# A change to a kernel

A Trainium2 kernel in raw Bass. Each change is traced through the code before it is run; then its result is given, and at the end why.

## The inputs

From the reference program:

~~~python
kernel_name = 'mk_gnn_resnorm_d4_gnn_r8_f1b6bf'
~~~

The reference program's inputs, by name, type and shape:

~~~text
x: float32 [6250, 128]
src: int32 [100000]
dst: int32 [100000]
edge_attr_128: float32 [100000, 128]
L0_gnn_w1: float32 [128, 128]
L0_gnn_b1: float32 [128]
L0_gnn_we: float32 [128, 128]
L0_gnn_be: float32 [128]
L0_gnn_eps: float32 []
L0_gnn_gn_weight: float32 [128]
L0_gnn_gn_bias: float32 [128]
L0_gnn_gn_mean_scale: float32 [128]
L1_gnn_W_w: float32 [128, 128]
L1_gnn_W_b: float32 [128]
L1_gnn_a_w: float32 [256, 1]
L1_gnn_a_b: float32 [1]
L2_gnn_Wq: float32 [128, 128]
L2_gnn_bq: float32 [128]
L2_gnn_Wk: float32 [128, 128]
L2_gnn_bk: float32 [128]
L2_gnn_Wv: float32 [128, 128]
L2_gnn_bv: float32 [128]
L3_gnn_re_w1: float32 [384, 256]
L3_gnn_re_b1: float32 [256]
L3_gnn_re_w2: float32 [256, 128]
L3_gnn_re_b2: float32 [128]
L3_gnn_oe_w1: float32 [128, 256]
L3_gnn_oe_b1: float32 [256]
L3_gnn_oe_w2: float32 [256, 128]
L3_gnn_oe_b2: float32 [128]
L3_gnn_ea_w1: float32 [256, 256]
L3_gnn_ea_b1: float32 [256]
L3_gnn_ea_w2: float32 [256, 128]
L3_gnn_ea_b2: float32 [128]
~~~

## The kernel

This version passes the check below. Parts that the changes do not touch are left out, as marked.

~~~python
from contextlib import ExitStack
import numpy as np
import concourse.bass as bass
from concourse import mybir
from concourse.alu_op_type import AluOpType as ALU
F32 = mybir.dt.float32
BF16 = mybir.dt.bfloat16
I32 = mybir.dt.int32
ACT = mybir.ActivationFunctionType
AX = mybir.AxisListType
P = 128
N, E, D = 6250, 100000, 128
HID = 256
# ... lines 14 to 17 left out
ET = (E + P - 1) // P
EP = ET * P
PAD_NODE = RT * P - 1
G = 4
GROUPS = 4
U = G * GROUPS
ITERS = 2 * -(-(ET + RT - 1) // (2 * U))
RING = 64
TILE_GROUPS = -(-ET // G)
# ... lines 27 to 29 left out
SB = -(-(STEPS + U) // P)
ST = SB * P
PAIR = 2
SLOTS = 10
SORTED = PAIR * ((EP + RT * (PAIR * P - 1)) // (PAIR * P))
SORTED = SLOTS * G * -(-SORTED // (SLOTS * G))
ROW = D + 2
KEPT = 2 * G * HID // D
# ... lines 38 to 60 left out
def staggered(per, *stages):
    def fixed(turns):
        for t in turns:
            for stage, lag, count in stages:
                if 0 <= t - lag < count:
                    stage(*divmod(t - lag, per))
    fixed(range(max(lag + count for _, lag, count in stages)))
# ... lines 68 to 77 left out
def phase_tables(nc, k, table0, table, agg):
    with ExitStack() as c:
        sb = lambda n, s, d: c.enter_context(nc.sbuf_tensor(n, s, d))
        sem = semaphores(nc, c, "t_")
# ... lines 82 to 107 left out
        loaded, spread, rows, gathered = sem("loaded"), sem("spread"), sem("rows"), k.gathered
# ... lines 109 to 117 left out
        of_bank = lambda b, n: k.psum[:, b, 0:n * D].rearrange("p (t d) -> p t d", d=D)
        with nc.Block() as block:
# ... lines 120 to 283 left out
            def _(pe):
                pe.wait_ge(rows, 1)
                for n in range(2):
                    for b, (first, past) in enumerate(((0, 512), (512, ET))):
                        mm = pe.matmul(k.psum[:, 2 * n + b, 0:past - first], k.ones[0:1, :], pair[0:1, n, first:past],
                                       start=True, stop=True)
                mm.then_inc(spread, 1)
                def multiply(g):
# ... lines 292 to 295 left out
                    for q in range(n):
                        mm = pe.matmul(k.psum[:, 6 + g % 2, q * D:(q + 1) * D], tile_t[:, g % 2, q, :],
# ... lines 298 to 300 left out
                for g, (at, n) in enumerate(quads):
                    if g >= 2:
                        pe.wait_ge(x_copied, g - 1)
                    for q in range(n):
                        mm = pe.transpose(k.psum[:, 4 + g % 2, q * P:(q + 1) * P], k.X[:, at + q, :], k.ident[:])
# ... lines 306 to 310 left out
                for j in range(SB):
# ... lines 312 to 314 left out
                    pe.transpose(k.psum[:, 2 * (j % 2) + 1, 0:P], srcf[:, j, :], k.ident[:]).then_inc(turned, 1)
class Linear:
    def __init__(self, nc, k, sem, name, X, W, cols, bias, OUT, turned_x, tiles, norm, scale=1.0, per=4, shared=None,
                 on_scalar=0):
        self.nc, self.k, self.X, self.W, self.bias, self.OUT = nc, k, X, W, bias, OUT
        self.turned_x, self.norm, self.scale, self.cols, self.shared = turned_x, norm, scale, cols, shared
# ... lines 321 to 328 left out
        self.turned, self.copied, self.product, self.moved, self.added, self.stored = (
            sem(name + n) for n in ("_turned", "_copied", "_product", "_moved", "_added", "_stored"))
    def bank(self, n, at):
        return 2 + self.banks * (n % self.ring) + at // self.fit
    def wait_sums(self, eng, n):
        if n < self.on_scalar:
            eng.wait_ge(self.moved, n + 1)
        else:
            eng.wait_ge(self.added, n - self.on_scalar + 1)
    def tensor(self, pe):
        first = self.shared
        def turn(n):
# ... lines 341 to 346 left out
            for q in range(t):
                mm = pe.transpose(self.k.psum[:, n % 2, q * P:(q + 1) * P], self.X[:, at + q, :], self.k.ident[:])
            mm.then_inc(self.turned, 1)
        def multiply(n):
# ... lines 351 to 357 left out
            for q in range(t):
                mm = pe.matmul(self.k.psum[:, self.bank(n, q), (q % self.fit) * self.cols:(q % self.fit + 1) * self.cols],
                               self.turned_x[:, at + q, :], self.W, start=True, stop=True)
            mm.then_inc(self.product, 1)
# ... lines 362 to 372 left out
    def scalar_moves(self, a, upto):
        for n in range(self.scalar_sums, min(upto, self.on_scalar)):
            first, t = self.chunks[n]
            a.wait_ge(self.product, n + 1)
# ... lines 377 to 382 left out
    def vector(self, v, upto=NT):
        for n in range(self.sums, min(upto, self.count)):
            first, t = self.chunks[n]
            v.wait_ge(self.product, n + 1)
# ... lines 387 to 395 left out
            ins.then_inc(self.added, 1)
            self.sums = n + 1
    def store(self, sp, table):
        for n, (at, t) in enumerate(self.chunks):
            self.wait_sums(sp, n)
            sp.dma_start(table[:, at:at + t, :], self.OUT[:, at:at + t, :]).then_inc(self.stored, 16)
# ... lines 402 to 408 left out
class Norm:
    ROOM = 10 * NT
    def __init__(self, nc, c, sem, name, cuts, on_vector, room=None):
        self.nc, self.cuts, self.on_vector = nc, cuts, on_vector
        if room is None:
            room = c.enter_context(nc.sbuf_tensor(name + "norm", [P, self.ROOM], F32))[:]
# ... lines 415 to 461 left out
        for at, t in linear.chunks:
# ... lines 463 to 483 left out
        for n, (at, t) in enumerate(linear.chunks):
# ... lines 485 to 495 left out
        linear.scalar_copies(a, linear.count)
        linear.scalar_moves(a, linear.count)
def phase_conv_edges(nc, k, table, agg, room):
    with ExitStack() as c:
        sb = lambda n, s, d: c.enter_context(nc.sbuf_tensor("c0_" + n, s, d))
        sem = semaphores(nc, c, "c0_")
        idx = sb("idx", [P, 2, U], I32)
# ... lines 503 to 508 stand in the diff
        ea_free, row_free, idx_ready, pool_turn = sem("ea_free"), sem("row_free"), sem("idx_ready"), sem("pool_turn")
        product, summed, msg_ready, oh_ready, spread, added = (
            sem(n) for n in ("product", "summed", "msg_ready", "oh_ready", "spread", "added"))
        same_high = sb("same_high", [P, SB, P], BF16)
        matched, counted, marked = sem("matched"), sem("counted"), sem("marked")
# ... lines 514 to 520 stand in the diff
            def _(sp):
                def load(i, j):
# ... lines 523 to 529 stand in the diff
                    if j % GROUPS == 0:
                        g.wait_ge(idx_ready, TURNS * i + j // GROUPS + 1)
                    g.wait_ge(row_free, PER * i + j + 1)
                    g.sem_inc(pool_turn, 1)
                    for q in range(G):
                        u = G * (j % GROUPS) + q
                        g.indirect_dma_start(out=rows[:, u, :], out_offset=None, in_=table,
                                             in_offset=bass.IndirectOffsetOnAxis(ap=idx[:, j // GROUPS % 2, u:u + 1], axis=0)
                                             ).then_inc(row_in[u], 16)
                staggered(PER, (gather, 0, TILE_GROUPS))
            @block.tensor
# ... lines 541 to 555 stand in the diff
                def sum_into_nodes(i, j):
                    n = PER * i + j
                    if j % GROUPS == 0:
                        regs["slot"] = load_steps(nc, pe, k.slot, n * G, RING - 1)
                    pe.wait_ge(msg_ready, min(n + 1, TILE_GROUPS) if isinstance(n, int) else n + 1)
                    pe.wait_ge(summed, min(n + 4, TILE_GROUPS + 2) if isinstance(n, int) else n + 4)
# ... lines 562 to 577 stand in the diff
                v.sem_inc(row_free, GROUPS)
                v.sem_inc(added, 2 * G)
                v.memset(k.count[:, :, CYCLES:NT], 0.0)
                for n in range(2):
                    v.tensor_copy(idx[:, n, :], k.tile_idx[:, n * U:(n + 1) * U]).then_inc(idx_ready, 1)
                rel, hi, live = k.rel_cols[:], k.hi_cols, oh[:].rearrange("p a q d -> p (a q d)")[:, 0:ST]
                v.tensor_scalar(live, rel, 0.0, None, ALU.is_ge).then_inc(marked, 1)
                v.wait_ge(marked, 1)
                v.scalar_tensor_tensor(out=live, in0=rel, scalar=float(P), in1=live, op0=ALU.is_lt, op1=ALU.mult).then_inc(marked, 1)
                v.wait_ge(marked, 2)
                v.scalar_tensor_tensor(out=hi, in0=hi, scalar=1.0, in1=live, op0=ALU.add, op1=ALU.mult).then_inc(marked, 1)
# ... lines 589 to 595 stand in the diff
                                        ALU.is_equal).then_inc(matched, 1)
                def count_high(i, j):
                    if j % GROUPS == 2:
                        n = TURNS * i + j // GROUPS
                        v.wait_ge(matched, n + 1)
                        v.tensor_reduce(k.count[:, :, bass.ds(n, 1)], same_high[:], AX.X, ALU.add).then_inc(counted, 1)
                def one_hot(i, j):
                    n = PER * i + j
                    v.wait_ge(spread, n + 1)
                    v.tensor_tensor(oh[:, j % 2], lane.unsqueeze(1).to_broadcast([P, G, P]),
                                    k.rel_cols[:, bass.ds(n * G, G)].unsqueeze(2).to_broadcast([P, G, P]),
                                    ALU.is_equal).then_inc(oh_ready, 1)
                def message(i, j):
                    n = PER * i + j
# ... lines 610 to 617 stand in the diff
                def next_idx(i, j):
                    n = TURNS * i + j // GROUPS + 2
                    if j % GROUPS == GROUPS - 1 and not (isinstance(n, int) and n >= CYCLES):
                        v.tensor_copy(idx[:, j // GROUPS % 2, :], k.tile_idx[:, bass.ds(n * U, U)]).then_inc(idx_ready, 1)
                regs = {}
                def add_sums(i, j):
                    n = PER * i + j
                    if j % GROUPS == 0:
                        regs["node"] = load_steps(nc, v, k.ek[1], n * G, RT - 1)
                    v.wait_ge(spread, n + 3)
                    for q in range(G):
# ... lines 629 to 635 stand in the diff
class Order:
    def __init__(self, nc, k, c, sem, room):
        self.nc, self.k = nc, k
        at = [0]
        def take(shape, kind=F32):
            n = int(np.prod(shape[1:]))
            a = room[0:shape[0], at[0]:at[0] + n]
            at[0] += n
            a = a if kind == F32 else a.bitcast(kind)
            return a.rearrange("p (a b) -> p a b", a=shape[1]) if len(shape) == 3 else a
        self.count16 = c.enter_context(nc.sbuf_tensor("o_count16", [P, SB, NT], BF16))
# ... lines 647 to 650 left out
        self.node, self.nought = take([P, SB]), take([P, NT])
# ... lines 652 to 655 left out
        self.cast, self.summed, self.digits_known, self.stored, self.table_known, self.kept, self.got = (
            sem(n) for n in ("order_cast", "order_summed", "digits_known", "digits_stored", "table_known", "table_kept", "table_got"))
    def tensor(self, pe):
# ... lines 659 to 665 left out
        for j in range(SB):
            mm = pe.matmul(of(SB), k.ones16[:], self.count16[:, j, :], start=(j == 0), stop=(j == SB - 1))
        mm.then_inc(self.summed, 1)
# ... lines 669 to 672 left out
    def find_last(self, link, v):
        k = self.k
        v.wait_ge(self.summed, 1)
# ... lines 676 to 680 left out
        link(v.tensor_scalar(self.spare, k.lane[:, 0:NT], float((SORTED + U) // PAIR + 1), None, ALU.add))
# ... lines 682 to 688 left out
    def find_places(self, link, v):
        k = self.k
        link(v.tensor_tensor(self.first, self.upto, self.tiles_f, ALU.subtract))
        link(v.scalar_tensor_tensor(out=self.base, in0=self.first.unsqueeze(1).to_broadcast([P, SB, NT]), scalar=float(PAIR * P),
# ... lines 693 to 702 left out
        v.tensor_copy(self.table, self.node).then_inc(self.table_known, 1)
    def sync(self, sp):
# ... lines 705 to 710 left out
        with nc.allow_non_contiguous_dma(reason="a column per block of steps"):
            sp.dma_start(k.order_dram[0].rearrange("(j p) -> p j", p=P), self.table).then_inc(self.kept, 16)
        sp.wait_ge(self.kept, 16)
# ... lines 714 to 726 left out
def phase_place(nc, k, Y, S1, H, scores, by_src, room, room16, order_room):
    G8 = 8
    PER = U // G8
    WIDE = NT + 1
    with ExitStack() as c:
        sb = lambda n, s, d: c.enter_context(nc.sbuf_tensor("p_" + n, s, d))
        sem = semaphores(nc, c, "p_")
        norm = Norm(nc, c, sem, "n0_", (slice(0, 15), slice(15, 36), slice(36, NT)), 1)
# ... lines 735 to 744 left out
        used = 2 * U * P
# ... lines 746 to 755 left out
        rows = room[:, 0:U * ROW].rearrange("p (u d) -> p u d", d=ROW)
        pen, far = (room[:, U * ROW + n * ST:U * ROW + (n + 1) * ST] for n in range(2))
        idx = c.enter_context(nc.sbuf_tensor("p_idx", [P, U], I32))
# ... lines 759 to 761 left out
        part = c.enter_context(nc.sbuf_tensor("p_part", [P, 4, U], F32))
# ... lines 763 to 768 left out
        chain, ready, preset, bias_in, sp_turn, pool_turn = (
            sem(n) for n in ("chain", "ready", "preset", "bias_in", "sp_turn", "pool_turn"))
# ... lines 771 to 776 left out
        with nc.Block() as block:
# ... lines 778 to 798 left out
            def _(pe):
# ... lines 800 to 813 left out
                regs = {}
# ... lines 815 to 817 left out
                        regs["node"] = load_steps(nc, pe, k.ek[1], i * U, RT - 1)
# ... lines 819 to 824 left out
                def score(i, j):
# ... lines 826 to 829 left out
                    for q in range(G8):
                        cols = k.psum[:, j, q * WIDE:(q + 1) * WIDE]
                        pe.matmul(cols[:, 0:NT], is_lo[:, j, q * P:(q + 1) * P], src_score[:], start=True, stop=True)
                        mm = pe.matmul(cols[:, NT:WIDE], is_rel[:, j, q * P:(q + 1) * P],
                                       H[:, bass.ds(regs["node"][G8 * j + q], 1), D + 1:D + 2], start=True, stop=True)
                    mm.then_inc(scored, 1)
                def expand(i, j):
                    n = PER * i + j
                    for h in range(2):
                        pe.wait_ge(rows_ready, 2 * n + h + 1)
                        for q in range(G * h, G * h + G):
                            mm = pe.matmul(k.psum[:, 4 + 2 * j + h, (q % G) * D:(q % G + 1) * D],
# ... lines 842 to 846 left out
            def _(a):
# ... lines 848 to 867 left out
                def copy(i, j):
                    n = PER * i + j
                    if not (isinstance(i, int) and i == 0):
                        for u in range(G8 * j, G8 * j + G8):
                            a.wait_ge(row_out[u], 16 * i)
                    a.sem_inc(slot_free, 1)
                    for h in range(2):
                        a.wait_ge(expanded, 2 * n + h + 1)
                        nc.scalar.copy(rows[:, G8 * j + G * h:G8 * j + G * h + G, 0:D],
                                       k.psum[:, 4 + 2 * j + h, :].rearrange("p (q d) -> p q d", d=D)).then_inc(rows_ready, 1)
# ... lines 878 to 1008 left out
def phase_attend(nc, k, by_src, scores, agg, room):
    TURNS = SORTED // (SLOTS * G)
# ... lines 1011 to 1013 left out
    with ExitStack() as c:
        sem = semaphores(nc, c, "a_")
        ring = room[:, 0:SLOTS * G * ROW].rearrange("p (s d) -> p s d", d=ROW)
        oh = room[:, SLOTS * G * ROW:SLOTS * G * (ROW + P)].rearrange("p (b q e) -> p b q e", b=SLOTS, q=G)
# ... lines 1018 to 1020 left out
        weighed, scaled, pool_scaled, oh_ready, product, added, zero = (
            sem(n) for n in ("weighed", "scaled", "pool_scaled", "oh_ready", "product", "added", "zero"))
# ... lines 1023 to 1028 left out
        lane, lane_set = k.psum[:, 5, 0:P], sem("lane_set")
        sums = lambda g, h: k.psum[:, g % BANKS:g % BANKS + 1, h * D:(h + 1) * D]
        with nc.Block() as block:
# ... lines 1032 to 1065 left out
            def _(pe):
# ... lines 1067 to 1074 left out
                with pe.Fori(0, TURNS) as i:
                    for g in range(SLOTS):
# ... lines 1077 to 1081 left out
                        for q in range(G):
                            mm = pe.matmul(sums(g, q // PAIR)[:, 0, :], oh[:, g, q, :], ring[:, g * G + q, 0:D],
# ... lines 1084 to 1095 left out
            def _(v):
# ... lines 1097 to 1110 left out
                regs = {}
# ... lines 1112 to 1120 left out
                        regs["node"] = load_steps(nc, v, k.order, n * PAIRS, NT - 1, SLOTS * PAIRS)
# ... lines 1122 to 1128 left out
def phase_heads(nc, k, attended, Y, KV, table, Q, agg, AW, room, before):
    with ExitStack() as c:
        sb = lambda n, s, d: c.enter_context(nc.sbuf_tensor("h_" + n, s, d))
        sem = semaphores(nc, c, "h_")
        norm = Norm(nc, c, sem, "h_", (slice(0, 12), slice(12, 32), slice(32, NT)), 1)
        node_chain, zeroed = sem("node_chain"), sem("zeroed")
        idx = sb("idx", [P, U], I32)
        rows = room[:, 0:U * 2 * D].rearrange("p (u d) -> p u d", d=2 * D)
        rel = sb("rel", [P, GROUPS, G * P], BF16)
        used = U * 2 * D
# ... lines 1139 to 1144 left out
        oh = sb("oh", [P, 2, G, P], F32)
# ... lines 1146 to 1150 left out
        row_in = k.row_in
        idx_ready, pool_turn, sp_turn = sem("idx_ready"), sem("pool_turn"), sem("sp_turn")
        apart, oht_ready, oh_ready, product, kq_ready, clipped, weighed, msg_ready, spread, added, zero, chain = (
            sem(n) for n in ("apart", "oht_ready", "oh_ready", "product", "kq_ready", "clipped", "weighed", "msg_ready", "spread",
                             "added", "zero", "chain"))
        rel_flat = k.rel_rows.rearrange("(o s) e -> o (s e)", o=1)
        lane, lane_set = k.psum[:, 7, 0:P], sem("lane_set")
        sums = lambda j, q: k.psum[:, 2 + 2 * (j % 2) + q // 2, (q % 2) * AW:(q % 2 + 1) * AW]
        with nc.Block() as block:
# ... lines 1160 to 1169 left out
            def _(g):
                g.wait_ge(kv.stored, 16 * kv.count)
                for i in range(ITERS):
                    for u in range(U):
                        if u % G == 0:
                            g.wait_ge(idx_ready, GROUPS * i + u // G + 1)
                            g.wait_ge(msg_ready, GROUPS * i + u // G + 1)
                            g.sem_inc(pool_turn, 1)
                        g.indirect_dma_start(out=rows[:, u, :], out_offset=None, in_=table,
                                             in_offset=bass.IndirectOffsetOnAxis(ap=idx[:, u:u + 1], axis=0)
                                             ).then_inc(row_in[u], 16)
            @block.tensor
            def _(pe):
# ... lines 1183 to 1185 left out
                pe.matmul(lane, k.ident[:], k.lane[:], start=True, stop=True).then_inc(lane_set, 1)
                regs = {}
                def expand(i, j):
                    if j == 0:
                        regs["node"] = load_steps(nc, pe, k.ek[1], i * U, RT - 1)
# ... lines 1191 to 1193 left out
                    for q in range(G):
                        mm = pe.matmul(k.psum[:, j % 2, q * D:(q + 1) * D], oht[:, j % 2, q * P:(q + 1) * P],
                                       Q[:, bass.ds(regs["node"][G * j + q], 1), :], start=True, stop=True)
                    mm.then_inc(product, 1)
                def sum_into_nodes(i, j):
                    n = GROUPS * i + j
                    pe.wait_ge(msg_ready, n + 1 + GROUPS)
                    pe.wait_ge(kq_ready, min(n + 5, GROUPS * ITERS + 2) if isinstance(n, int) else n + 5)
                    pe.wait_ge(oh_ready, n + 1)
                    pe.wait_ge(added, G * n + G)
                    for q in range(G):
                        mm = pe.matmul(sums(j, q), oh[:, j % 2, q, :], msg[:, j % 2, q, :], start=True, stop=True)
                    mm.then_inc(spread, 1)
                pipeline(ITERS, GROUPS, expand, sum_into_nodes, lags=(0, 2))
            @block.scalar
            def _(a):
# ... lines 1210 to 1212 left out
                nc.scalar.copy(agg.rearrange("p t w -> p (t w)"), k.none[:].to_broadcast([P, NT * AW])).then_inc(zeroed, 1)
# ... lines 1214 to 1219 left out
                def is_nought(i, j):
                    n = GROUPS * i + j
                    a.wait_ge(apart, n + 1 + GROUPS)
                    if not (isinstance(n, int) and n < 2):
                        a.wait_ge(product, n - 1)
# ... lines 1225 to 1233 left out
            def _(v):
# ... lines 1235 to 1237 left out
                v.sem_inc(added, 2 * G)
                def stage(i, j):
                    v.tensor_copy(idx[:, G * j:G * j + G], k.src_cols[:, bass.ds(i * U + G * j, G)]).then_inc(idx_ready, 1)
# ... lines 1241 to 1258 left out
                v.wait_ge(lane_set, 1)
                def sum_matrix(i, j):
                    v.wait_ge(spread, GROUPS * i + j + 1)
                    v.tensor_tensor(oh[:, j % 2], lane.unsqueeze(1).to_broadcast([P, G, P]),
                                    k.rel_cols[:, bass.ds(i * U + G * j, G)].unsqueeze(2).to_broadcast([P, G, P]),
                                    ALU.is_equal).then_inc(oh_ready, 1)
                def key_times_query(i, j):
                    v.wait_ge(product, GROUPS * i + j + 1)
                    for q in range(G):
                        v.wait_ge(row_in[G * j + q], 16 * i + 16 * (before + 1))
                    v.tensor_tensor(kq[:], k.psum[:, j % 2, :].rearrange("p (q d) -> p q d", d=D),
                                    rows[:, G * j:G * j + G, 0:D], ALU.mult).then_inc(kq_ready, 1)
# ... lines 1271 to 1278 left out
                def messages(i, j):
                    v.wait_ge(weighed, GROUPS * i + j + 1)
                    v.tensor_tensor(msg[:, j % 2, :, 0:D].rearrange("p q (h e) -> p q h e", e=HD),
                                    rows[:, G * j:G * j + G, D:2 * D].rearrange("p q (h e) -> p q h e", e=HD),
                                    msg[:, j % 2, :, D:D + HEADS].unsqueeze(3).to_broadcast([P, G, HEADS, HD]),
                                    ALU.mult).then_inc(msg_ready, 1)
                    stage(i + 1, j)
                regs = {}
                def add(q):
                    def add_one(i, j):
                        if j == 0 and q == 0:
                            regs["node"] = load_steps(nc, v, k.ek[1], i * U, RT - 1)
# ... lines 1291 to 1293 left out
                        t = bass.ds(regs["node"][G * j + q], 1)
                        v.wait_ge(added, G * n + q + 2 * G)
                        v.tensor_tensor(agg[:, t, :], agg[:, t, :], sums(j, q).unsqueeze(1), ALU.add).then_inc(added, 1)
# ... lines 1297 to 1299 left out
def phase_relation(nc, k, attended, AW, Y, S, x_kept, PS, table, Dh, agg, spare, before):
    with ExitStack() as c:
        sb = lambda n, s, d: c.enter_context(nc.sbuf_tensor("r_" + n, s, d))
        sem = semaphores(nc, c, "r_")
        room = k.X[:, 0:KEPT, :].rearrange("p t d -> p (t d)")
        rows = spare[:, 0:U * HID].rearrange("p (u d) -> p u d", d=HID)
        msg = room.rearrange("p (h q d) -> p h q d", h=2, d=HID)
        inv = k.early_cols[:, 0:NT * HEADS].rearrange("p (t h) -> p t h", h=HEADS)
        at = 2 * G * P
        norm = Norm(nc, c, sem, "r_", cuts=(slice(0, 16), slice(16, 36), slice(36, NT)), on_vector=2,
                    room=k.early_cols[:, at:at + Norm.ROOM])
        deg_t = k.early_cols[0:NT, at + Norm.ROOM:at + Norm.ROOM + P]
        deg_turned, deg_copied, deg_stored = sem("deg_turned"), sem("deg_copied"), sem("deg_stored")
        w1 = k.w["L3_gnn_re_w1"]
        of_source = Linear(nc, k, sem, "ps", k.X[:], w1[:, 0:HID], HID, k.none[:].to_broadcast([P, HID]), PS, S, NT, norm,
                           on_scalar=7)
        of_target = Linear(nc, k, sem, "dh", k.X[:], w1[:, HID:2 * HID], HID, k.b["L3_gnn_re_b1"][:], Dh, S, RT, norm,
# ... lines 1317 to 1327 stand in the diff
        apart, oht_ready, oh_ready, product, summed, msg_ready, spread, added = (
            sem(n) for n in ("apart", "oht_ready", "oh_ready", "product", "summed", "msg_ready", "spread", "added"))
        rel_flat = k.rel_rows.rearrange("(o s) e -> o (s e)", o=1)
        hidden = lambda j, q: k.psum[:, 2 * (j % 2) + q // 2, (q % 2) * HID:(q % 2 + 1) * HID]
        sums = lambda j, q: k.psum[:, 4 + 2 * (j % 2) + q // 2, (q % 2) * HID:(q % 2 + 1) * HID]
        with nc.Block() as block:
            @block.sync
            def _(sp):
                sp.wait_ge(deg_copied, 1)
                sp.dma_start(k.deg_dram, deg_t).then_inc(deg_stored, 16)
                of_source.store(sp, table.rearrange("(p t) d -> p t d", p=P))
                sp.dma_start(x_kept[:, 0:KEPT, :], k.X[:, 0:KEPT, :]).then_inc(x_stored, 16)
                sp.wait_ge(of_source.product, of_source.count)
                for to, of in ((w1[:, 0:HID], k.small["L3_gnn_ea_w1"][0:D, :]), (k.kv[:], k.small["L3_gnn_ea_w1"][D:2 * D, :]),
                               (k.kv_b[:], k.small["L3_gnn_re_w2t"])):
                    sp.dma_start(to, of).then_inc(weights_in, 16)
                for i in range(ITERS):
                    tile = load_steps(nc, sp, k.ek[0], i * U, ET - 1)
                    for u in range(U):
                        j = u // G
                        if u % G == 0:
                            at = bass.ds((i * U + u) * P, G * P)
# ... lines 1350 to 1358 stand in the diff
            def _(g):
                g.wait_ge(of_source.stored, 16 * of_source.count)
                for i in range(ITERS):
# ... lines 1362 to 1371 stand in the diff
                pe.sem_inc(product, GROUPS)
                pe.wait_ge(node_chain, 1)
                pe.transpose(k.psum[0:NT, 7, 0:P], k.degree[:], k.ident[:]).then_inc(deg_turned, 1)
                of_source.tensor(pe)
                of_target.tensor(pe)
                of_target.wait_sums(pe, of_target.count - 1)
                regs = {}
                def hidden_product(i, j):
                    if j == 0:
                        regs["node"] = load_steps(nc, pe, k.ek[1], i * U, RT - 1)
                    n = GROUPS * i + j
# ... lines 1383 to 1394 stand in the diff
                    pe.wait_ge(oh_ready, n + 1)
                    pe.wait_ge(added, G * n + G)
                    for q in range(G):
                        mm = pe.matmul(sums(j, q), oh[:, j % 2, q, :], msg[:, j % 2, q, :], start=True, stop=True)
                    mm.then_inc(spread, 1)
                pipeline(ITERS, GROUPS, hidden_product, sum_into_nodes, lags=(0, 2))
            @block.scalar
            def _(a):
# ... lines 1403 to 1405 left out
                nc.scalar.copy(agg.rearrange("p t w -> p (t w)"), k.none[:].to_broadcast([P, NT * HID])).then_inc(zeroed, 1)
                def distance(i, j):
                    n = GROUPS * i + j
                    a.wait_ge(rel_in[j], 16 * i + 16)
                    if not (isinstance(n, int) and n < 2):
                        a.wait_ge(oht_ready, n - 1)
                    nc.scalar.activation(away[:, j % 2, :], rel[:, j, :], ACT.Abs, bias=k.minus_part[:, 0:1]).then_inc(apart, 1)
                def is_nought(i, j):
                    n = GROUPS * i + j
                    a.wait_ge(apart, n + 1 + GROUPS)
                    if not (isinstance(n, int) and n < 2):
                        a.wait_ge(product, n - 1 + GROUPS)
                    nc.scalar.activation(oht[:, j % 2, :], away[:, j % 2, :], ACT.Relu, bias=k.ones[:, 0:1],
                                         scale=-1.0).then_inc(oht_ready, 1)
                def act(i, j):
                    a.wait_ge(summed, 2 * (GROUPS * i + j) + 10)
# ... lines 1422 to 1424 left out
            def _(v):
                v.sem_inc(summed, 2 * GROUPS)
                v.sem_inc(spread, 2)
                v.sem_inc(added, 2 * G)
                def stage(i, j):
                    v.tensor_copy(idx[:, G * j:G * j + G], k.src_cols[:, bass.ds(i * U + G * j, G)]).then_inc(idx_ready, 1)
# ... lines 1431 to 1438 left out
                def join_heads(cut, step):
                    n = cut.stop - cut.start
                    if step == 0:
                        link(v.tensor_tensor(Y[:, cut, :].rearrange("p t (h e) -> p t h e", e=HD),
                                             attended[:, cut, 0:D].rearrange("p t (h e) -> p t h e", e=HD),
                                             inv[:, cut, :].unsqueeze(3).to_broadcast([P, n, HEADS, HD]), ALU.mult))
# ... lines 1445 to 1451 left out
                def sum_matrix(i, j):
                    v.wait_ge(spread, GROUPS * i + j + 1)
                    for h in range(2):
                        ins = v.tensor_tensor(oh[:, j % 2, 2 * h:2 * h + 2], k.lane[:].unsqueeze(1).to_broadcast([P, 2, P]),
# ... lines 1456 to 1458 left out
                def add_rows(h):
                    def add_half(i, j):
                        if h == 0:
                            v.wait_ge(product, GROUPS * i + j + 1 + GROUPS)
                        for q in (2 * h, 2 * h + 1):
                            v.wait_ge(row_in[G * j + q], 16 * i + 16 * (before + 1))
                        v.tensor_tensor(msg[:, j % 2, 2 * h:2 * h + 2, :].rearrange("p q d -> p (q d)"),
                                        k.psum[:, 2 * (j % 2) + h, :],
                                        rows[:, G * j + 2 * h:G * j + 2 * h + 2, :].rearrange("p q d -> p (q d)"),
                                        ALU.add).then_inc(summed, 1)
# ... lines 1469 to 1471 left out
                regs = {}
                def add_sums(q):
                    def add_one(i, j):
                        if j == 0 and q == 0:
                            regs["node"] = load_steps(nc, v, k.ek[1], i * U, RT - 1)
# ... lines 1477 to 1480 left out
                        v.wait_ge(added, G * n + q + 2 * G)
                        v.tensor_tensor(agg[:, t, :], agg[:, t, :], sums(j, q).unsqueeze(1), ALU.add).then_inc(added, 1)
# ... lines 1483 to 1485 left out
def phase_update(nc, k, x_kept, agg, Y, room, out):
    with ExitStack() as c:
        sb = lambda n, s, d: c.enter_context(nc.sbuf_tensor("u_" + n, s, d))
        sem = semaphores(nc, c, "u_")
# ... lines 1490 to 1501 left out
        weighed, folded, fold_copied, turned, copied, hidden, active, product, added, based = (
# ... lines 1503 to 1509 left out
        with nc.Block() as block:
# ... lines 1511 to 1534 left out
            def _(pe):
                for h in range(2):
                    pe.matmul(k.psum[:, 3, h * HID:(h + 1) * HID], re2t[:, h * P:(h + 1) * P], b_in[:], start=True, stop=True)
                for h in range(2):
                    mm = pe.matmul(k.psum[:, 4, h:h + 1], b_in[:, h * P:(h + 1) * P], re_b2[:], start=True, stop=True)
                mm.then_inc(folded, 1)
                def turn(n):
# ... lines 1542 to 1544 left out
                    for f in range(3):
                        if n >= 1:
                            pe.wait_ge(copied, 3 * (n - 1) + f + 1)
                        for q in range(t):
                            of = k.X[:, at + q, :] if f == 0 else agg[:, at + q, (f - 1) * P:f * P]
                            mm = pe.transpose(k.psum[:, f, q * P:(q + 1) * P], of, k.ident[:])
                        mm.then_inc(turned, 1)
                def hide(n):
# ... lines 1553 to 1557 left out
                    for h in range(2):
                        for f in range(3):
                            mm = pe.matmul(hidden_bank(n, h), w_in[:, f, h * P:(h + 1) * P], tile_t[:, n % 2, f, 0:width],
                                           start=(f == 0), stop=(f == 2))
                        mm.then_inc(hidden, 1)
                def give(n):
                    pe.wait_ge(active, 2 * n + 2)
                    if n >= 1:
                        pe.wait_ge(added, n)
                    for q in range(chunks[n][1]):
                        for h in range(2):
                            mm = pe.matmul(out_bank(n)[:, q * D:(q + 1) * D], hid[:, n % 2, h, q * P:(q + 1) * P], w_out[:, h, :],
                                           start=(h == 0), stop=(h == 1))
                    mm.then_inc(product, 1)
# ... lines 1572 to 1588 left out
            def _(v):
# ... lines 1590 to 1593 left out
                def copy(n):
                    width = chunks[n][1] * P
                    if n >= 2:
                        v.wait_ge(hidden, 2 * n - 2)
                    for f in range(3):
                        v.wait_ge(turned, 3 * n + f + 1)
                        v.tensor_copy(tile_t[:, n % 2, f, 0:width], k.psum[:, f, 0:width]).then_inc(copied, 1)
                def weigh(n):
# ... lines 1602 to 1604 left out
                    if n >= 2:
                        v.wait_ge(product, n - 1)
                    for h in range(2):
                        v.wait_ge(hidden, 2 * n + h + 1)
# ... lines 1609 to 1611 left out
                def add(n):
                    at, t = chunks[n]
                    v.wait_ge(product, n + 1)
                    v.wait_ge(based, n + 1)
                    v.tensor_tensor(Y[:, at:at + t, :], Y[:, at:at + t, :], out_bank(n).rearrange("p (t d) -> p t d", d=D),
                                    ALU.add).then_inc(added, 1)
                def count(n):
                    at, t = chunks[n]
                    v.wait_ge(added, n + 1)
# ... lines 1621 to 1628 left out
                unrolled(COUNT, copy, weigh, add, count, finish, lags=(0, 1, 3, 4, 5))
TRANSPOSED = {"L0_gnn_w1t": "L0_gnn_w1", "L0_gnn_wet": "L0_gnn_we", "L3_gnn_re_w2t": "L3_gnn_re_w2"}
AS_THEY_ARE = ("L1_gnn_W_w", "L2_gnn_Wq", "L2_gnn_Wk", "L2_gnn_Wv", "L3_gnn_re_w1", "L3_gnn_ea_w1", "L3_gnn_ea_w2")
# ... lines 1632 to 1634 left out
RESIDENT = ("L0_gnn_w1t", "L0_gnn_wet", "L1_gnn_W_w", "L2_gnn_Wq", "L3_gnn_re_w1")
ROWS_RESIDENT = ("L0_gnn_b1", "L0_gnn_be", "L0_gnn_gn_weight", "L0_gnn_gn_bias", "L0_gnn_gn_mean_scale",
                 "L1_gnn_W_b", "L1_gnn_a_w", "L2_gnn_bq", "L3_gnn_re_b1")
def build(nc, ap, out):
    k = Kit()
    k.small = ap
    k.ea_t, k.src, k.dst = ap["ea_t"], ap["src"], ap["dst"]
    dram = lambda n, s, d: nc.dram_tensor(n, s, d, kind="Internal").ap()
    k.ek_dram = dram("ek_dram", (2, ST), I32)
    k.deg_dram = dram("deg_dram", (NT, P), F32)
    k.rel_rows = dram("rel_rows", (ST, P), BF16)
# ... lines 1646 to 1651 stand in the diff
    x_dram = dram("x_dram", (NP, D), F32)
    by_src = dram("by_src", ((SORTED + U + RT * PAIR) * P, ROW), F32)
    tiled = lambda t: t.rearrange("(t p) d -> p t d", p=P)
    with ExitStack() as c:
        sb = lambda n, s, d: c.enter_context(nc.sbuf_tensor(n, s, d))
        k.psum = c.enter_context(nc.psum_tensor("psum", [P, 8, 512], F32))
        k.lane_i, k.part_i = sb("lane_i", [P, P], I32), sb("part_i", [P, 1], I32)
        k.lane, k.part, k.minus_part = sb("lane", [P, P], F32), sb("part", [P, 1], F32), sb("minus_part", [P, 1], F32)
        k.ident, k.ones = sb("ident", [P, P], F32), sb("ones", [P, P], F32)
        k.earlier, k.ones16, k.worth = sb("earlier", [P, P], BF16), sb("ones16", [P, P], BF16), sb("worth", [P, P], BF16)
# ... lines 1662 to 1683 left out
        k.row_in = [c.enter_context(nc.semaphore(f"row_in{u}")) for u in range(U)]
        k.row_out = [c.enter_context(nc.semaphore(f"row_out{u}")) for u in range(U)]
        k.gathered = c.enter_context(nc.semaphore("gathered"))
# ... lines 1687 to 1704 left out
        Dh = r3[:, 0:NT * HID].rearrange("p (t d) -> p t d", d=HID)
        phase_relation(nc, k, agg2, AW, half3(0), half3(1), tiled(x_dram), R1[:], table_ps, Dh, R1[:], r3[:, NT * HID:],
                       CYCLES + ITERS)
        phase_update(nc, k, tiled(x_dram), R1[:], half3(0), r3[:, NT * D:], out)
def layout(inputs):
    x = np.zeros((NP, D), np.float32)
    x[:N] = inputs["x"]
    ea_t = np.zeros((D, TILE_GROUPS * G * P), np.float32)
# ... lines 1713 to 1739 left out
~~~

## The check

Each version is built for the chip and then run in the instruction-level simulator with its race detector on. The run must end, and the outputs must be finite and agree with the reference within bounds. A version can fail by a data race, a semaphore race, a deadlock, NaN or inf, wrong values, a read of memory that it has not written, or a refusal by the build. The simulator fills memory that was never written with NaN and refuses most reads of bytes that still belong to an earlier tile.

## Change 1, to the kernel above

~~~diff
--- before.py
+++ after.py
@@ -503,6 +503,12 @@
         ring = room[:, 0:RING * D].rearrange("p (u d) -> p u d", d=D)
         rows = room[:, RING * D:(RING + U) * D].rearrange("p (u d) -> p u d", d=D)
         ea = room[:, (RING + U) * D:(RING + 2 * U) * D].rearrange("p (j e) -> p j e", e=G * P)
+        used = (RING + 2 * U) * D
+        part = room[:, used:used + GROUPS * G * HID].rearrange("p (j q d) -> p j q d", j=GROUPS, d=HID)
+        used += GROUPS * G * HID
+        both = room[:, used:used + HID + D]
+        kept, both_ready, part_out = sem("kept"), sem("both_ready"), [sem(f"part_out{j}") for j in range(GROUPS)]
+        of_bank = lambda j, cols: k.psum[:, G * (j % 2):G * (j % 2) + G, cols]
         oh = sb("oh", [P, 2, G, P], F32)
         ea_in = [sem(f"ea_in{j}") for j in range(GROUPS)]
         row_in = k.row_in
@@ -514,7 +520,7 @@
         PER = RING // G
         TURNS = PER // GROUPS
         STEP_GROUPS = STEPS // G
-        lane, lane_set = k.psum[:, 7, 0:P], sem("lane_set")
+        lane = k.lane[:]
         of_ring = lambda j: ring[:, G * j:G * j + G, :]
         with nc.Block() as block:
             @block.sync
@@ -523,7 +529,14 @@
                     sp.wait_ge(ea_free, PER * i + j + 1)
                     sp.dma_start(ea[:, j % GROUPS, :], k.ea_t[:, bass.ds((PER * i + j) * (G * P), G * P)]
                                  ).then_inc(ea_in[j % GROUPS], 16)
-                staggered(PER, (load, 0, TILE_GROUPS))
+                def store(i, j):
+                    n = PER * i + j
+                    sp.wait_ge(kept, n + 3)
+                    sp.dma_start(k.edge_part[n * G * P:(n + 1) * G * P, :].rearrange("(q p) d -> p q d", p=P), part[:, j % GROUPS]
+                                 ).then_inc(part_out[j % GROUPS], 16)
+                staggered(PER, (load, 0, TILE_GROUPS), (store, GROUPS, TILE_GROUPS))
+                for j in range(GROUPS):
+                    sp.wait_ge(part_out[j], 16 * (TILE_GROUPS // GROUPS))
             @block.gpsimd
             def _(g):
                 def gather(i, j):
@@ -541,15 +554,16 @@
             def _(pe):
                 pe.sem_inc(ea_free, GROUPS)
                 pe.sem_inc(spread, 2)
-                pe.matmul(lane, k.ident[:], k.lane[:], start=True, stop=True).then_inc(lane_set, 1)
+                pe.wait_ge(both_ready, 2)
                 regs = {}
                 def edge_product(i, j):
                     n = PER * i + j
                     pe.wait_ge(summed, n + 1)
+                    pe.wait_ge(kept, n + 1)
                     pe.wait_ge(ea_in[j % GROUPS], 16 * (TURNS * i + j // GROUPS) + 16)
                     for q in range(G):
-                        mm = pe.matmul(k.psum[:, j % 2, q * D:(q + 1) * D], ea[:, j % GROUPS, q * P:(q + 1) * P],
-                                       k.w["L0_gnn_wet"][:], start=True, stop=True)
+                        mm = pe.matmul(k.psum[:, G * (j % 2) + q, 0:HID + D], ea[:, j % GROUPS, q * P:(q + 1) * P], both,
+                                       start=True, stop=True)
                     mm.then_inc(product, 1)
                     pe.wait_ge(product, n + 1)
                     pe.sem_inc(ea_free, 1)
@@ -562,16 +576,25 @@
                     pe.wait_ge(oh_ready, n + 1)
                     pe.wait_ge(added, G * n + G)
                     for q in range(G):
-                        mm = pe.matmul(k.psum[:, 2 + j % 2, q * D:(q + 1) * D], oh[:, j % 2, q, :],
+                        mm = pe.matmul(k.psum[:, G * (j % 2) + q, HID + D:HID + 2 * D], oh[:, j % 2, q, :],
                                        ring[:, bass.ds(regs["slot"][G * (j % GROUPS) + q], 1), :], start=True, stop=True)
                     mm.then_inc(spread, 1)
                 staggered(PER, (edge_product, 0, TILE_GROUPS), (sum_into_nodes, 1, STEP_GROUPS))
             @block.scalar
             def _(a):
+                a.sem_inc(kept, 2)
+                nc.scalar.copy(both[:, 0:HID], k.w["L3_gnn_re_w1"][:, 2 * HID:3 * HID]).then_inc(both_ready, 1)
+                nc.scalar.copy(both[:, HID:HID + D], k.w["L0_gnn_wet"][:]).then_inc(both_ready, 1)
+                def keep(i, j):
+                    turn = TURNS * i + j // GROUPS
+                    a.wait_ge(product, PER * i + j + 1)
+                    if turn > 0:
+                        a.wait_ge(part_out[j % GROUPS], 16 * turn)
+                    nc.scalar.copy(part[:, j % GROUPS], of_bank(j, slice(0, HID))).then_inc(kept, 1)
                 def act(i, j):
                     a.wait_ge(summed, PER * i + j + 3)
                     nc.scalar.activation(of_ring(j), of_ring(j), ACT.Silu).then_inc(msg_ready, 1)
-                staggered(PER, (act, 0, TILE_GROUPS))
+                staggered(PER, (keep, 0, TILE_GROUPS), (act, 0, TILE_GROUPS))
             @block.vector
             def _(v):
                 v.sem_inc(summed, 2)
@@ -589,7 +612,6 @@
                 v.wait_ge(marked, 3)
                 v.tensor_scalar(hi, hi, -1.0, None, ALU.add).then_inc(marked, 1)
                 v.wait_ge(marked, 4)
-                v.wait_ge(lane_set, 1)
                 def match_high(i, j):
                     if j % GROUPS == 0:
                         v.tensor_scalar(same_high[:], k.hi_rows[:], k.lane[:, bass.ds(TURNS * i + j // GROUPS, 1)], None,
@@ -610,8 +632,7 @@
                     v.wait_ge(product, n + 1)
                     for q in range(G):
                         v.wait_ge(row_in[G * (j % GROUPS) + q], 16 * (TURNS * i + j // GROUPS) + 16)
-                    v.tensor_tensor(of_ring(j).rearrange("p q d -> p (q d)"), k.psum[:, j % 2, :],
-                                    rows[:, G * (j % GROUPS):G * (j % GROUPS) + G, :].rearrange("p q d -> p (q d)"),
+                    v.tensor_tensor(of_ring(j), of_bank(j, slice(HID, HID + D)), rows[:, G * (j % GROUPS):G * (j % GROUPS) + G, :],
                                     ALU.add).then_inc(summed, 1)
                     v.wait_ge(summed, n + 3)
                     v.sem_inc(row_free, 1)
@@ -629,7 +650,7 @@
                         t = regs["node"][G * (j % GROUPS) + q]
                         v.wait_ge(added, G * n + q + 2 * G)
                         v.tensor_tensor(agg[:, bass.ds(t, 1), :], agg[:, bass.ds(t, 1), :],
-                                        k.psum[:, 2 + j % 2:3 + j % 2, q * D:(q + 1) * D], ALU.add).then_inc(added, 1)
+                                        k.psum[:, G * (j % 2) + q, HID + D:HID + 2 * D].unsqueeze(1), ALU.add).then_inc(added, 1)
                 staggered(PER, (match_high, 0, TILE_GROUPS), (one_hot, 0, STEP_GROUPS), (message, 0, TILE_GROUPS),
                           (next_idx, 0, TILE_GROUPS), (add_sums, 1, STEP_GROUPS), (count_high, 0, TILE_GROUPS))
                 v.wait_ge(counted, CYCLES)
@@ -1317,11 +1338,10 @@
                            shared=of_source)
         node_chain, zeroed, x_stored, weights_in = sem("node_chain"), sem("zeroed"), sem("x_stored"), sem("weights_in")
         idx = sb("idx", [P, U], I32)
-        ea = sb("ea", [P, U, P], F32)
         rel = sb("rel", [P, GROUPS, G * P], BF16)
         away, oht = (spare[:, U * HID + n * 2 * G * P:U * HID + (n + 1) * 2 * G * P].rearrange("p (b e) -> p b e", b=2) for n in range(2))
         oh = k.early_cols[:, 0:2 * G * P].rearrange("p (b q e) -> p b q e", b=2, q=G)
-        ea_in = [sem(f"ea_in{u}") for u in range(U)]
+        part_in = [sem(f"part_in{j}") for j in range(GROUPS)]
         rel_in = [sem(f"rel_in{n}") for n in range(GROUPS)]
         row_in = k.row_in
         idx_ready, pool_turn, sp_turn = sem("idx_ready"), sem("pool_turn"), sem("sp_turn")
@@ -1350,9 +1370,9 @@
                             sp.wait_ge(apart, GROUPS * i + j + 1)
                             sp.sem_inc(sp_turn, 1)
                             sp.dma_start(rel[:, j, :], rel_flat[:, at].to_broadcast([P, G * P])).then_inc(rel_in[j], 16)
-                            sp.wait_ge(product, GROUPS * i + j + 1)
+                            sp.wait_ge(summed, 2 * (GROUPS * i + j) + 2)
                             sp.sem_inc(sp_turn, 1)
-                        sp.dma_start(ea[:, u, :], k.ea_t[:, bass.ds(tile[u] * P, P)]).then_inc(ea_in[u], 16)
+                        sp.dma_start(rows[:, u, :], k.edge_part[bass.ds(tile[u] * P, P), :]).then_inc(part_in[j], 16)
                 sp.wait_ge(weights_in, 48)
                 sp.wait_ge(deg_stored, 16)
             @block.gpsimd
@@ -1362,10 +1382,10 @@
                     for u in range(U):
                         if u % G == 0:
                             g.wait_ge(idx_ready, GROUPS * i + u // G + 1)
-                            g.wait_ge(summed, 2 * (GROUPS * i + u // G) + 2)
+                            g.wait_ge(part_in[u // G], 16 * G * (i + 1))
                             g.sem_inc(pool_turn, 1)
                         g.indirect_dma_start(out=rows[:, u, :], out_offset=None, in_=table,
-                                             in_offset=bass.IndirectOffsetOnAxis(ap=idx[:, u:u + 1], axis=0)
+                                             in_offset=bass.IndirectOffsetOnAxis(ap=idx[:, u:u + 1], axis=0), compute_op=ALU.add
                                              ).then_inc(row_in[u], 16)
             @block.tensor
             def _(pe):
@@ -1383,12 +1403,9 @@
                     pe.wait_ge(summed, 2 * n + 6)
                     pe.wait_ge(oht_ready, n + 1)
                     for q in range(G):
-                        pe.wait_ge(ea_in[G * j + q], 16 * i + 16)
-                        pe.matmul(hidden(j, q), ea[:, G * j + q, :], k.w["L3_gnn_re_w1"][:, 2 * HID:3 * HID], start=True, stop=False)
                         mm = pe.matmul(hidden(j, q), oht[:, j % 2, q * P:(q + 1) * P],
-                                       Dh[:, bass.ds(regs["node"][G * j + q], 1), :], start=False, stop=True)
-                        if q == G - 1:
-                            mm.then_inc(product, 1)
+                                       Dh[:, bass.ds(regs["node"][G * j + q], 1), :], start=True, stop=True)
+                    mm.then_inc(product, 1)
                 def sum_into_nodes(i, j):
                     n = GROUPS * i + j
                     pe.wait_ge(msg_ready, n + 1)
@@ -1646,6 +1663,7 @@
     k.digit_dram = dram("digit_dram", (3, ST, NT), BF16)
     k.order_dram = dram("order_dram", (1, ST), I32)
     k.lo_rows = dram("lo_rows", (ST, P), BF16)
+    k.edge_part = dram("edge_part", (TILE_GROUPS * G * P, HID), F32)
     table0 = dram("table0", (NP, D), F32)
     table_kv = dram("table_kv", (NP, 2 * D), F32)
     table_ps = dram("table_ps", (NP, HID), F32)
~~~

### Trace

1. The diff by hunk, in order.
 - Conv setup: `part` (4×4×256), `both` (384 columns), semaphores `kept`, `both_ready`, `part_out[0..3]`, and view `of_bank` over banks 4(j%2)..4(j%2)+3.
 - `lane` moves from PSUM bank 7 to SBUF, and `lane_set` goes.
 - Sync gains `store` at lag 4 and four final waits.
 - PE: the edge product writes columns 0:384 of four banks; the node sum writes columns 384:512 of the same four.
 - ScalarE: two copies into `both`, and `keep`.
 - Vector: `message` and `add_sums` read the new columns.
 - Relation: `ea` and `ea_in` go, `part_in[0..3]` comes; SP fills `rows`, the gather accumulates, and the hidden product is one matmul.
 - `k.edge_part` appears in DRAM.

2. Counts. ET = 782 and TILE_GROUPS = 196, so 784 tiles fit the DRAM rows exactly. 196/4 = 49 stores fall on each `part_out[j]`; the last waits ask 16·49. They match.

3. Can `store` read `part` early? `kept` has a preset of 2; `store(n)` waits n+3, so keeps 0..n are done. For n=0 this is 3, for n=195 it is 198 = 2+196. `keep(n)` waits `part_out[j % GROUPS]` ≥ 16·turn, the full count of the previous store in that slot. At n=4 the wait is 16, from store 0. The next store on that semaphore cannot start before this keep, so no other increment can fill it.

4. Does SP's order deadlock? At t=4, SP does load 4 (`ea_free` ≥ 5, preset 4, so product 0), then store 0 (keep 0). `keep(4)` needs store 0, product 4 needs load 4, `kept` ≥ 5 and message 2. Nothing points back. At t=195, load 195 needs product 191, then store 191; the tail t=196..199 holds stores 192..195. No cycle.

5. `both`: ACT writes both pieces with two increments, and PE waits `both_ready` ≥ 2. Its source columns 2·HID..3·HID of `L3_gnn_re_w1` are resident; the load lines are left out. The matmul has 384 fp32 outputs from column 0, inside one 2 KiB bank. Columns 384:512 end exactly at the bank's edge. Legal.

6. Byte reuse of PSUM. `edge_product(n)` waits `summed` ≥ n+1 (preset 2, so message n-2) and `kept` ≥ n+1 (keep n-2). That frees columns 0:384 of its parity. `sum_into_nodes(n)` waits `added` ≥ 4n+4 (preset 8, so the adds of groups up to n-2), freeing columns 384:512. No bytes overlap without order. Does a later `start=True` lose a stored value? It clears bits and not data, and every product here is a single matmul, so values survive.

7. Byte ranges are not the only unit. The Trainium skill's PSUM page says two engines on one bank × quadrant at once collide, even on disjoint columns and even read against read. What keeps ScalarE and VectorE apart? `keep(n)` waits `a.wait_ge(product, PER * i + j + 1)` and the store. `message(n)` waits `v.wait_ge(product, n + 1)` and `row_in`. Take n=0: both wait product ≥ 1. ACT reads columns 0:256 of banks 0..3; DVE reads columns 256:384 of banks 0..3. `message` has no wait on `kept`, and `keep` none on `summed`. `row_in` comes from the gather, which does not depend on `keep(0)`. Nothing orders the pair.

8. PE against VectorE, a stronger pair because one side writes. Take n=0 and n=2. PE at t=1 issues `sum_into_nodes(0)` into banks 0..3, columns 384:512, then increments `spread` to 3. DVE at t=1 runs `message(1)`, then `add_sums(0)`, released by `spread` ≥ 3, reading those banks four times. PE at t=2 issues `edge_product(2)` into banks 0..3: `summed` ≥ 3 (message 0), `kept` ≥ 3 (keep 0), and `ea_in[2]` ≥ 16. None names `added`. The wait that could hold it, `added`, stands in `sum_into_nodes(1)`, later on PE, and covers only adds before group 0. `summed` ≥ 4, met before sum 0, gives message 1, which precedes `add_sums(0)` on DVE. So PE may write banks 0..3 while DVE still reads them.

9. Did the old layout have this? Products stood in banks 0 and 1, sums in 2 and 3, lane in 7; sum and product never shared a bank. A middle trip, n=100: `edge_product(102)` asks `summed` ≥ 103 and `kept` ≥ 103, and `add_sums(100)` remains open. At the end of the edge tiles the same pattern holds for products 194 and 195. The pairing repeats on each trip.

10. PE sum against ACT: `sum_into_nodes(n)` waits `msg_ready` ≥ n+1, from `act(n)`, behind `keep(n)` on ScalarE, whose queue is strict FIFO. Message n is covered by `summed`. That pair closes.

11. `lane` as `k.lane[:]`: the iota table was already read in this phase by `match_high`, so it is written. With `lane_set` gone no PSUM lane is read here.

12. Relation buffers. `summed` preset is 8; SP waits 2n+2, so group n-4 has been added before `rows` is refilled. At n=4 this is 10 = 8+2. The gather waits `part_in[j]` ≥ 64(i+1), all four loads full; the next trip's loads cannot start before this group is added. The accumulate thus follows its base write. It is issued from GpSimd, the only generator that accumulates, and names each element once.

13. Early `rows` write: SP comes there after `of_source.store`, which waits all source sums. Where `attended` lies is in left-out lines. `hidden_product` keeps `summed` and `oht_ready`; its single increment gives `product` 4+n+1, the value its waiters use.

14. Space: conv takes 12288+4096+384 = 16768 floats of `room`, whose size is left out, so the total cannot be formed.

15. Weighing: bytes, counts and semaphores of the changed parts hold, and the arithmetic of the split sum is right. What stays open is sharing of banks: ACT with DVE on every product, and `edge_product(n+2)` with `add_sums(n)`, met in the first groups of the conv phase. The forecast is a PSUM bank conflict reported as a data race; the doubt is whether the detector works by bank or by byte, in which case the change would pass.

Verdict before the run: it fails with a data race (chance of passing: 45 in 100).

### Result

The version failed with a data race.

~~~text
PsumBankConflict: PSUM bank conflict (core 0): DVE READ(psum) and the earlier Activation READ(psum) both use PSUM bank 0, partitions 0-31, and nothing orders them: the earlier instruction is Activation instruction #18 and engine DVE is only synchronized with Activation instructions through #17.
Prior Instruction I-14383 : ACT TensorCopy wait:S[c0_product]>=1 out=[dt.float32@R3_set+12288:[[19200, 128], [1, 1024]]] in=[dt.float32@psum_set:[[4096, 128], [512, 4], [1, 256]]]  update:S[c0_kept]++1
Current Instruction I-15382 : DVE TensorTensor wait:S[row_in3]>=16 out=[dt.float32@R3_set:[[19200, 128], [1, 512]]] in=[dt.float32@psum_set+256:[[4096, 128], [512, 4], [1, 128]], dt.float32@R3_set+8192:[[19200, 128], [1, 512]]] op=AluOpType.add  update:S[c0_summed]++1
~~~

## Trying a fix

Step 7 found it: Activation #18, which updates `c0_kept`, is `keep(0)`; the DVE read of 128 columns at `psum+256` is `message(0)`, synchronized only through #17. Step 8's pair, `edge_product(n+2)` against `add_sums(n)`, is the same slip. `kept` and `added` supply both orders.

~~~diff
--- before.py
+++ after.py
@@ -561,4 +561,5 @@
                     pe.wait_ge(summed, n + 1)
                     pe.wait_ge(kept, n + 1)
+                    pe.wait_ge(added, G * n + G)
                     pe.wait_ge(ea_in[j % GROUPS], 16 * (TURNS * i + j // GROUPS) + 16)
                     for q in range(G):
@@ -633,4 +634,5 @@
                     for q in range(G):
                         v.wait_ge(row_in[G * (j % GROUPS) + q], 16 * (TURNS * i + j // GROUPS) + 16)
+                    v.wait_ge(kept, n + 3)
                     v.tensor_tensor(of_ring(j), of_bank(j, slice(HID, HID + D)), rows[:, G * (j % GROUPS):G * (j % GROUPS) + G, :],
                                     ALU.add).then_inc(summed, 1)
~~~

With preset 2, `kept` at n+3 puts `message(n)` after `keep(n)`. With preset 8, `added` at 4n+4 covers `add_sums(n-2)` before product n. No cycle appears: the sum and the add of group n-2 precede product n in their queues, and `keep(n)` needs only product n and store n-4. The main doubt is a fault hidden in the relation phase, whose buffers rest partly on left-out lines. A pass is likely. Chance of passing: 82 in 100.

The patched version passed the check.

The pass confirms that the two waits together satisfy the bank check; neither was tried alone, and the patched version was not run on a chip. The patch cures the fault with real order, and gives up the overlap of `keep(n)` with `message(n)` and of product n+2 with `add_sums(n)`. The forecast's "precede product n in their queues" fits PE's sum only: the add stands on Vector, ahead of `message(n)`. A wait on `summed` in `keep` could order the readers instead.

## Why change 1 failed

The rule that decides the case is in the Trainium skill's PSUM page: bank × quadrant counts, not bytes, and two reads by different engines collide. Before the change ScalarE read no product bank in this phase, and products and node sums never shared a bank.

A run on a chip could go wrong: the skill page measured ScalarE-read with VectorE-read on one bank × quadrant raising `PSUM_COLLISION`, with mostly wrong data. That needs the reads to overlap in time; not run here.

The trace in hindsight. Step 7 decided it. Step 8's second pair follows from the code, but no run reported it: the patched version closes it together with the first. Step 15's list leaves out one more pair, `keep(n+2)` against `add_sums(n)`, which the wait on `added` before product n+2 also orders. The failing result settles step 15's doubt, as the detector works by bank, and the pass bears out step 14's space: `R3_set` has 19200 floats per partition against 16768. Steps 5, 13 and 14 touched left-out lines and said so. Step 11 inferred that `k.lane` is written from its use by `match_high`, without the writing line.

To carry over. When a change lets two of TensorE, ScalarE and VectorE access one PSUM bank in the same 32-partition quadrant, check that semaphores order those accesses against each other, reads against reads included. A shared wait on the matmul leaves its two readers free to collide, on disjoint columns too.
